# A change to a kernel

A Trainium2 kernel in raw Bass. Each change is traced through the code before it is run; then its result is given, and at the end why.

## The inputs

From the reference program:

~~~python
kernel_name = 'mk_decoder_preln_d1_seqx_r8_f0fbf6'
~~~

The reference program's inputs, by name, type and shape:

~~~text
x: float32 [4, 512, 128]
ctx_1024: float32 [4, 77, 128]
L0_attn_W_query: float32 [128, 128]
L0_attn_W_key: float32 [128, 128]
L0_attn_W_value: float32 [128, 128]
L0_xattn_fm_w: float32 [8, 8]
L0_xattn_fm_b: float32 [8]
L0_xattn_fc_w: float32 [128, 256]
L0_xattn_fc_b: float32 [128]
L0_ffn_Wqkv: float32 [6, 128, 3072]
L0_ffn_q_scale: float32 [6, 64]
L0_ffn_k_scale: float32 [6, 64]
L0_ffn_Wo: float32 [6, 1024, 128]
L0_ffn_ln_g: float32 [6, 128]
L0_ffn_ln_b: float32 [6, 128]
L0_ffn_W1: float32 [6, 128, 682]
L0_ffn_b1: float32 [6, 682]
L0_ffn_W2: float32 [6, 341, 128]
L0_ffn_b2: float32 [6, 128]
~~~

## The kernel

This version passes the check below. Parts that the changes do not touch are left out, as marked.

~~~python
from contextlib import ExitStack
import numpy as np
import concourse.bass as bass
from concourse import mybir
ALU = mybir.AluOpType
ACT = mybir.ActivationFunctionType
AX = mybir.AxisListType
F32 = mybir.dt.float32
F32R = mybir.dt.float32r
I32 = mybir.dt.int32
P = 128
D = 128
BATCH, SEQ = 4, 512
GPB = SEQ // P
DEPTH = 6
NIT = DEPTH * BATCH
HEADS, DH = 16, 64
INNER = HEADS * DH
WIN = 32
PAIRS = HEADS // 2
FF = 341
FCH = [(0, 128), (128, 128), (256, FF - 256)]
WPARTS = [INNER, INNER, INNER, 2 * FF]
WAT = [sum(WPARTS[:n]) for n in range(4)]
WCOLS = sum(WPARTS)
CTX = 77
XH, XE, XF = 16, 8, 16
ATT_SCALE = 1.0 / float(np.sqrt(128.0))
NEG = -1e30
RSQRT_MAGIC = float(0x5F3759DF)
LN_EPS = 1e-5
FFN_PLACES = {(0, 2): 0, (0, 3): 1, (2, 2): 2, (2, 4): 3, (2, 5): 4, (3, 1): 5, (3, 2): 6, (3, 3): 7, (3, 6): 8, (3, 5): 9}
FJOBS = 10
DMAS_FFN = 11
def rotary_tables():
    f = np.float32
    half = np.arange(0, DH, 2, dtype=f)
# ... lines 38 to 65 left out
def causal_mask():
    q = np.arange(P)[:, None]
    return np.where(np.arange(P)[None, :] <= q, 0.0, NEG).astype(np.float32)
def feature_heads():
    return (np.arange(P)[:, None] // XF == np.arange(XH // 2)[None, :]).astype(np.float32)
def feature_signs():
    return np.where(np.arange(P)[:, None] % XF < XE, 1.0, -1.0).astype(np.float32)
def cnt(it, per, c):
    return it * per + c
def need(eng, semaphore, value):
    if isinstance(value, int) and value <= 0:
        return
    eng.wait_ge(semaphore, value)
def rsqrt_guess(v, y, w):
    return v.tensor_scalar(y.bitcast(I32), w.bitcast(I32), -0.5, RSQRT_MAGIC, ALU.mult, ALU.add)
def rsqrt_step(v, n, y, w, t):
    if n == 0:
        return v.scalar_tensor_tensor(out=t, in0=y, scalar=-0.5, in1=y, op0=ALU.mult, op1=ALU.mult)
    if n == 1:
        return v.tensor_tensor(t, t, w, ALU.mult)
    return v.scalar_tensor_tensor(out=y, in0=t, scalar=1.5, in1=y, op0=ALU.add, op1=ALU.mult)
def bcast(ap, axis, n):
    u = ap.unsqueeze(axis)
    shape = list(u.shape)
    shape[axis] = n
    return u.broadcast_to(shape)
def rows(dram, n):
    return bass.AP(tensor=dram.tensor, offset=dram.offset, ap=[[0, n]] + [list(x) for x in dram.ap])
def decoder(nc, a, out):
    with ExitStack() as ctx:
        def sb(name, shape, dt=F32):
            return ctx.enter_context(nc.sbuf_tensor(name, shape, dt))
        k = dict(
            bank=[ctx.enter_context(nc.psum_tensor(f"bank{i}", [P, 512], F32)) for i in range(8)],
# ... lines 100 to 105 left out
            skip_d=nc.dram_tensor("skip", [P, BATCH * GPB * D], F32, kind="Internal").ap(),
            ident=sb("ident", [P, P]),
            mask=sb("mask", [P, 2, P]),
            w_hi=nc.dram_tensor("w_high", [DEPTH, P, WCOLS], F32, kind="Internal").ap(),
            w_lo=nc.dram_tensor("w_low", [DEPTH, P, WCOLS], F32, kind="Internal").ap(),
# ... lines 111 to 116 left out
def front(nc, part, a, k):
    bank, stream, ident, mask, rot = (k[n] for n in ("bank", "stream", "ident", "mask", "rot"))
    def sb(name, shape, dt=F32):
        return part.enter_context(nc.sbuf_tensor("front_" + name, shape, dt))
    def sem(name):
        return part.enter_context(nc.semaphore("front_" + name))
    T = BATCH * GPB
    NJ = XH // 4
    CW = 4 * CTX
    VW = 32
# ... lines 127 to 167 left out
    mv = sb("mv", [P, T, 2])
    lw = sb("lw", [P, 3, T])
# ... lines 170 to 179 left out
    s_sc, s_nm, s_pa, s_paT_p, s_paT = sem("scores_made"), sem("max_ready"), sem("p_ready"), sem("pT_made"), sem("pT_ready")
# ... lines 181 to 203 left out
    ALL_SMALL = 16 * (len(small) - 3 + NJ)
    x_d = a["x"].rearrange("b (j p) d -> p (b j) d", p=P)
    N = GPB * NJ
    with nc.Block() as block:
# ... lines 208 to 211 left out
            def split(layer):
                for c in range(4):
                    need(sp, s_low, 8 * layer + (2 * c - 6))
                    cols = slice(WAT[c], WAT[c] + WPARTS[c])
                    src = a["L0_ffn_Wqkv"][layer, :, cols] if c < 3 else a["L0_ffn_W1"][layer, :, :]
                    sp.dma_start(raw[:, cols], src).then_inc(s_raw[c], 16)
                for c in range(4):
                    sp.wait_ge(s_low, 8 * layer + (2 * c + 2))
                    cols = slice(WAT[c], WAT[c] + WPARTS[c])
                    sp.dma_start(k["w_hi"][layer, :, cols], high[:, cols].bitcast(F32)).then_inc(s_wst[c], 16)
                    sp.dma_start(k["w_lo"][layer, :, cols], low[:, cols].bitcast(F32)).then_inc(s_wst[c], 16)
# ... lines 223 to 244 left out
            def low_weights(layer, c, half):
                lo, hi = (0, 512) if half == 0 else (512, WPARTS[c])
                cols = slice(WAT[c] + lo, WAT[c] + hi)
                pool.wait_ge(s_high, 4 * layer + (c + 1))
                pool.tensor_tensor(low[:, cols], raw[:, cols], high[:, cols].bitcast(F32),
                                   ALU.subtract).then_inc(s_low, 1)
# ... lines 251 to 380 left out
            def round_weights(layer, c):
                act.wait_ge(s_raw[c], 16 * (layer + 1))
                need(act, s_wst[c], 32 * layer)
                cols = slice(WAT[c], WAT[c] + WPARTS[c])
                act.copy(high[:, cols], raw[:, cols]).then_inc(s_high, 1)
# ... lines 386 to 464 left out
        def _(dve):
            links = [0]
            def link(ins, wait=True):
                links[0] += 1
                ins.then_inc(s_link, 1)
                if wait:
                    dve.wait_ge(s_link, links[0])
            def drop_links():
                dve.wait_ge(s_link, links[0])
                dve.sem_inc(s_link, -links[0])
                links[0] = 0
            w, y, t = lw[:, 0, :], lw[:, 1, :], lw[:, 2, :]
            def statistics():
                for j in range(T):
                    link(dve.bn_stats(st[:, j, :], stream[:, j, :]), j == T - 1)
                for j in range(T):
                    link(dve.bn_aggr(mv[:, j, :], st[:, j, :]), j == T - 1)
                link(dve.tensor_scalar(w, mv[:, :, 1], LN_EPS, None, ALU.add))
                link(rsqrt_guess(dve, y, w))
                for _ in range(3):
                    for n in range(3):
                        link(rsqrt_step(dve, n, y, w, t))
                drop_links()
            def normalise_row(b):
                dve.nop(nofuse=True)
                for j in range(GPB):
                    i = b * GPB + j
                    last = dve.tensor_scalar(xn[:, j, :], stream[:, i, :], mv[:, i, 0:1], lw[:, 1, bass.ds(i, 1)],
                                             ALU.subtract, ALU.mult)
                last.then_inc(s_xn, 1)
# ... lines 495 to 497 left out
            with dve.Fori(0, BATCH) as b:
                def tile(j):
                    return stream[:, b * GPB + j, :]
# ... lines 501 to 508 left out
                for i in range(GPB):
# ... lines 510 to 512 left out
                    dve.scalar_tensor_tensor(out=tile(i), in0=bank[2 * (i % 2)][:, 0:P], scalar=ainv[:, i:i + 1],
                                             in1=tile(i), op0=ALU.mult, op1=ALU.add).then_inc(s_att, 1)
                drop_links()
            dve.wait_ge(s_att, T)
            statistics()
            with dve.Fori(0, BATCH) as b:
                def tile(j):
                    return stream[:, b * GPB + j, :]
# ... lines 521 to 525 left out
                last.then_inc(s_kx, 1)
                dve.tensor_tensor(zrow[:, :], bank[4][0:CTX, 2 * P:3 * P], fmrow[:, :], ALU.add).then_inc(s_zr, 1)
                for n in range(N + 9):
                    if n < N:
# ... lines 530 to 534 left out
                        dve.tensor_tensor(xd[:, n % 2, :].rearrange("p (h s) -> p h s", h=4), sc,
                                          bcast(xmax[:, n % 2, :], 2, CTX), ALU.subtract).then_inc(s_xd, 1)
                    if 1 <= n < N + 1:
                        m = n - 1
# ... lines 539 to 544 left out
                    if n >= 9 and (n - 9) % NJ == NJ - 1:
                        g = (n - 9) // NJ
                        dve.wait_ge(s_fc, cnt(b, GPB, g + 1))
                        link(dve.tensor_tensor(tile(g), bank[0][:, 0:D], tile(g), ALU.add))
                        dve.tensor_tensor(tile(g), tile(g), fcb[:, :], ALU.add).then_inc(s_xadd, 1)
                drop_links()
            dve.wait_ge(s_xadd, T)
# ... lines 552 to 555 left out
def stack(nc, part, a, k, out):
    bank, stream, ident, mask, rot = (k[n] for n in ("bank", "stream", "ident", "mask", "rot"))
    def sb(name, shape, dt=F32):
        return part.enter_context(nc.sbuf_tensor(name, shape, dt))
    def sem(name):
        return part.enter_context(nc.semaphore(name))
# ... lines 562 to 571 left out
    lnb = sb("lnb", [P, 1])
    b1c = sb("b1c", [P, 6])
    sq = sb("sq", [P, 2, 512])
    qk_c = sb("qk_c", [P, 2, 2, INNER])
    qk_s = sb("qk_s", [P, 2, INNER])
    ssq = sb("ssq", [P, 2, 2 * HEADS])
    nrm = sb("nrm", [P, 2, 2 * HEADS])
    ntmp = sb("ntmp", [P, 2 * HEADS])
    qT = sb("qT", [P, PAIRS, P])
    kT = sb("kT", [P, PAIRS, WIN + SEQ])
    v_own = sb("v_own", [P, GPB, INNER])
    v_back = sb("v_back", [P, GPB, INNER])
    smax = sb("smax", [P, 2, PAIRS])
    sdif = sb("sdif", [P, 2, 512])
# ... lines 586 to 591 left out
    f_x = sb("f_x", [P, GPB, D])
    f_xT = sb("f_xT", [P, SEQ + 1])
    f_n = sb("f_n", [P, GPB, D])
    f_nT = sb("f_nT", [P, SEQ], F32R)
    f_nT_lo = sb("f_nT_lo", [P, SEQ], F32R)
    f_v = sb("f_v", [P, 2, SEQ])
    f_h = sb("f_h", [P, 3, SEQ])
    st = sb("st", [P, GPB, 6])
    mv = sb("mv", [P, GPB, 2])
    lw = sb("lw", [P, 3, GPB])
    total = v_own[:, 0:2, :].rearrange("p a (b d) -> p (a b) d", d=D)
    names = dict(
        zeroed="edges_zeroed", wq_in="wq_in", wk_in="wk_in", wv_in="wv_in", wo_in="wo_in", wf_in="ffn_weights_in",
        xs_r="xs_ready", xt_p="xT_made", xt_r="xT_ready", xlo="x_low_ready", proj="proj_made", ab="cos_sin_ready", sqr="squares_ready",
        red="square_sums_ready", nr="norms_ready", rotd="rotated", qkn="qk_normed", v_r="values_ready",
        qkT_p="qkT_made", qkT_r="qkT_ready", sc="scores_made", sub="scores_read", dif="scores_less_max", ex="exp_ready", ps="prob_sums_ready",
        pn="prob_normed", pT_p="probT_made", pT_r="probT_ready", av="av_made", av_r="att_ready", aT_p="attT_made",
        aT_r="attT_ready", wo_p="attn_out_made", added="attn_added", fx="ffn_x_ready",
        f_p="ffn_made", f1="ffn_shifted_ready", f2="ffn_shiftedT_ready", f3="ffn_normed", f4="ffn_normedT_ready", f5="ffn_low_ready",
        fg="ffn_gate_ready", fv="ffn_value_ready", fh="ffn_hidden_ready", fadd="ffn_added", link="dve_chain",
        sum_r="out_summed", skip_in="skip_in", stored="out_stored")
    s = {key: sem(name) for key, name in names.items()}
    class Step:
        def __init__(self, it, j):
            self.it, self.j = it, j
        def on(self, off):
            return not isinstance(self.it, int) or 0 <= GPB * self.it + self.j + off < GPB * NIT
        def next(self):
            return Step(self.it, self.j + 1) if self.j < GPB - 1 else Step(self.it + 1, 0)
        def count(self, per, off, c):
            return self.it * (per * GPB) + (per * (self.j + off) + c)
        def idx(self, off):
            return (self.j + off) % GPB
        def slot(self, off):
            return (self.it * GPB + (self.j + off)) % (BATCH * GPB)
        def par(self, off):
            return (self.j + off) % 2
    def round_on(it, back):
        return not isinstance(it, int) or 0 <= it - back < NIT
    def weights_due(it, back, dmas):
        return ((it - back) // BATCH + 1) * (16 * dmas)
    shifted = [sem(f"values_shifted_{j}") for j in range(GPB)]
    def need_shifted(eng, q, off):
        row, j = (q.j + off) // GPB, (q.j + off) % GPB
        need(eng, shifted[j], (q.it + (row + 1)) * (16 if j == 0 else 32))
    w_d = {n: a["L0_ffn_" + n] for n in ("Wo", "ln_g", "ln_b", "b1", "W2", "b2")}
    NPROJ = 6
    FIRST_LOOP = 3
    def rounds(eng, body):
        for it in range(FIRST_LOOP):
            body(it)
        with eng.Fori(FIRST_LOOP, NIT - 1) as it:
            body(it)
        for it in (NIT - 1, NIT, NIT + 1):
            body(it)
    with nc.Block() as block:
        @block.sync
        def _(sp):
            def load(layer, part_no):
                cols = slice(INNER * part_no, INNER * (part_no + 1))
                for dst, src in ((w_hi, k["w_hi"]), (w_lo, k["w_lo"])):
                    sp.dma_start(dst[:, cols].bitcast(F32), src[layer, :, cols]).then_inc(s[("wq_in", "wk_in", "wv_in")[part_no]], 16)
            def load_wo(layer):
                sp.dma_start(wo[:, :, :], w_d["Wo"][layer, :, :].rearrange("(c p) d -> p c d", p=P)).then_inc(s["wo_in"], 16)
            def load_ffn(layer):
# ... lines 657 to 660 left out
                lo, m = FCH[2]
                sp.dma_start(w2[0:m, 2, :], w2_d[lo:lo + m, :]).then_inc(s["wf_in"], 16)
                def col(v):
                    return v.rearrange("(p o) -> p o", o=1)
# ... lines 665 to 667 left out
                for n in range(2):
                    sp.dma_start(b1c[:, 3 * n:3 * n + 2],
                                 b1[FF * n:FF * n + 2 * P].rearrange("(c p) -> p c", p=P)).then_inc(s["wf_in"], 16)
                    sp.dma_start(b1c[0:m, 3 * n + 2:3 * n + 3], col(b1[FF * n + lo:FF * n + lo + m])).then_inc(s["wf_in"], 16)
                sp.dma_start(w2[m:m + 1, 2, :], w_d["b2"][layer:layer + 1, :]).then_inc(s["wf_in"], 16)
            with nc.allow_non_contiguous_dma(reason="bias columns"):
# ... lines 674 to 677 left out
                def shift_values(it, j):
                    q = Step(it, j)
                    sp.wait_ge(s["v_r"], q.count(2, 0, 2))
                    if j > 0:
                        sp.dma_start(v_back[0:WIN, j, :], v_own[P - WIN:P, j - 1, :]).then_inc(shifted[j], 16)
                    sp.dma_start(v_back[WIN:P, j, :], v_own[0:P - WIN, j, :]).then_inc(shifted[j], 16)
                def load_next(layer, n):
                    sp.wait_ge(s["proj"], NPROJ * (BATCH * GPB * (layer + 1) - 1) + 2 * n + 2)
                    load(layer + 1, n)
# ... lines 687 to 711 left out
        def _(pe):
            front_job = [None]
            def shared_bank(reader, value):
                if front_job[0] is not None:
                    pe.wait_ge(*front_job[0])
                front_job[0] = (s[reader], value)
            def transpose_x(q):
                if not q.on(1):
                    return
                shared_bank("xt_r", q.count(1, 1, 1))
                pe.wait_ge(s["xlo"], q.count(1, 1, 1))
                for n in range(2):
                    last = pe.transpose(bank[7][:, P * n:P * n + P], xs_part[:, q.par(1), n, :].bitcast(F32), ident[:, :])
                last.then_inc(s["xt_p"], 1)
            def ffn_job(q, n):
# ... lines 727 to 746 left out
                elif n == 2:
                    pe.wait_ge(s["wf_in"], weights_due(q.it, 2, DMAS_FFN))
                    pe.wait_ge(s["f3"], row + 1)
                    for c in range(GPB):
                        last = pe.transpose(b7[:, P * c:P * c + P], f_n[:, c, :], ident[:, :])
# ... lines 752 to 768 left out
            def ffn_place(q, place):
                if (q.j, place) in FFN_PLACES:
                    ffn_job(q, FFN_PLACES[q.j, place])
            def transpose_qk(q, kind):
                for half in range(2):
                    if half == 0:
                        pe.wait_ge(s["qkn"], q.count(2, -2, kind + 1))
                    if kind == 0:
                        need(pe, s["pT_r"], q.count(2, -4, half + 1))
                    else:
                        pe.wait_ge(s["qkT_r"], q.count(4, -2, half + 1))
                    for c in range(4):
                        pair = 4 * half + c
                        last = pe.transpose(bank[2 + half][:, P * c:P * c + P],
                                            qk_c[:, q.par(-2), kind, P * pair:P * pair + P], ident[:, :])
                    last.then_inc(s["qkT_p"], 1)
            def scores(q, half):
                b = bank[4 + half]
                if half == 0:
                    need(pe, s["av_r"], q.count(2, -4, 2))
                else:
                    need(pe, s["sub"], q.count(2, -3, 2))
                pe.wait_ge(s["qkT_r"], q.count(4, -2, 3 + half))
                j = q.idx(-2)
                pe.nop(nofuse=True)
                for c in range(4):
                    pair = 4 * half + c
                    for w in range(4):
                        for hp in range(2):
# ... lines 798 to 800 left out
                            last = pe.matmul(
# ... lines 802 to 804 left out
                                start=True, stop=True)
                last.then_inc(s["sc"], 1)
            def transpose_prob(q, half):
                pe.wait_ge(s["pn"], q.count(2, -3, half + 1))
                if q.on(-4):
                    pe.wait_ge(s["aT_r"], q.count(2, -4, half + 1))
                else:
                    need(pe, s["qkT_r"], q.count(4, -2, 3 + half))
                for c in range(4):
                    last = pe.transpose(bank[2 + half][:, P * c:P * c + P],
                                        prob[:, q.par(-3), 512 * half + P * c:512 * half + P * c + P], ident[:, :])
                last.then_inc(s["pT_p"], 1)
            def attend(q, half):
                if half == 0:
                    b = bank[6]
                    need(pe, s["av_r"], q.count(2, -4, 1))
                else:
                    b = bank[4]
                    if q.on(-2):
                        pe.wait_ge(s["sub"], q.count(2, -2, 1))
                    else:
                        pe.wait_ge(s["av_r"], q.count(2, -4, 2))
                pe.wait_ge(s["pT_r"], q.count(2, -3, half + 1))
                pe.wait_ge(s["v_r"], q.count(2, -3, half + 1))
                need_shifted(pe, q, -3)
                pe.nop(nofuse=True)
# ... lines 831 to 842 left out
            def transpose_att(q, half):
                pe.wait_ge(s["av_r"], q.count(2, -4, half + 1))
                if q.on(-2):
                    pe.wait_ge(s["qkT_r"], q.count(4, -2, 3 + half))
                else:
                    need(pe, s["pT_r"], q.count(2, -4, half + 1))
                for c in range(4):
                    last = pe.transpose(bank[2 + half][:, P * c:P * c + P],
                                        att[:, 512 * half + P * c:512 * half + P * c + P], ident[:, :])
                last.then_inc(s["aT_p"], 1)
            def out_proj(q):
                shared_bank("added", q.count(1, -4, 1))
                pe.wait_ge(s["aT_r"], q.count(2, -4, 2))
                if q.j == 0:
                    pe.wait_ge(s["wo_in"], weights_due(q.it, 1, 1))
                for c in range(PAIRS):
                    last = pe.matmul(bank[7][:, 0:D], attT[:, c, :], wo[:, c, :], start=(c == 0), stop=(c == PAIRS - 1))
                last.then_inc(s["wo_p"], 1)
            def project(q, n):
# ... lines 862 to 874 left out
                pe.matmul(bank[n % 2][:, :], xT[:, 0, lo:lo + P], w_hi[:, col:col + 512],
                          start=False, stop=True).then_inc(s["proj"], 1)
            def body(it):
                first = Step(it, 0)
# ... lines 879 to 933 left out
        def _(act):
            def copy_x(q):
                if not q.on(2):
                    return
                need(act, s["xt_p"], q.count(1, 0, 1))
                act.copy(xs[:, q.par(2), :], stream[:, q.slot(2), :])
                act.copy(xs_part[:, q.par(2), 0, :], stream[:, q.slot(2), :]).then_inc(s["xs_r"], 1)
            def shift_x(q):
                if not q.on(1):
                    return
                act.wait_ge(s["xt_p"], q.count(1, 1, 1))
                need(act, s["proj"], q.count(NPROJ, -2, NPROJ))
                lo = P * q.idx(1)
                src = bank[7][:, 0:2 * P].rearrange("p (n t) -> p n t", n=2)
                act.copy(xT[0:64, :, lo:lo + P], src[0:64])
                act.copy(xT[64:P, :, lo + 1:lo + 1 + P], src[64:P]).then_inc(s["xt_r"], 1)
            def store_qkT(q, n):
                kind, half = n // 2, n % 2
                act.wait_ge(s["qkT_p"], q.count(4, -2, n + 1))
                need(act, s["sc"], q.count(2, -3, 2))
                src = bank[2 + half][:, :].rearrange("p (c t) -> p c t", c=4)
                if kind == 0:
                    dst = qT[:, 4 * half:4 * half + 4, :]
                else:
                    lo = WIN + P * q.idx(-2)
                    dst = kT[:, 4 * half:4 * half + 4, lo:lo + P]
                act.copy(dst, src).then_inc(s["qkT_r"], 1)
            def store_attT(q, half):
                act.wait_ge(s["aT_p"], q.count(2, -4, half + 1))
                need(act, s["wo_p"], q.count(1, -5, 1))
                act.copy(attT[:, 4 * half:4 * half + 4, :].rearrange("p c t -> p (c t)"),
                         bank[2 + half][:, :]).then_inc(s["aT_r"], 1)
            def store_probT(q, half):
                act.wait_ge(s["pT_p"], q.count(2, -3, half + 1))
                need(act, s["av"], q.count(2, -4, 2))
                act.copy(pT[:, 4 * half:4 * half + 4, :].rearrange("p c t -> p (c t)"),
                         bank[2 + half][:, :]).then_inc(s["pT_r"], 1)
            def exponentials(q, half):
                act.wait_ge(s["dif"], q.count(2, -2, half + 1))
                need(act, s["pT_p"], q.count(2, -4, half + 1))
                act.activation(prob[:, q.par(-2), 512 * half:512 * half + 512], sdif[:, half, :],
                               ACT.Exp).then_inc(s["ex"], 1)
            def store_att(q, half):
                act.wait_ge(s["av"], q.count(2, -3, half + 1))
                need(act, s["aT_p"], q.count(2, -4, half + 1))
                act.copy(att[:, 512 * half:512 * half + 512], bank[6 if half == 0 else 4][:, :]).then_inc(s["av_r"], 1)
            def squares(q, n):
                act.wait_ge(s["proj"], q.count(NPROJ, 0, n + 1))
                need(act, s["red"], q.count(4, 0, n - 1))
                act.activation(sq[:, n % 2, :], bank[n % 2][:, :], ACT.Square).then_inc(s["sqr"], 1)
            def store_values(q, n):
                act.wait_ge(s["proj"], q.count(NPROJ, 0, 5 + n))
                need(act, s["av"], q.count(2, -4, 2))
                need_shifted(act, q, -3)
                act.copy(v_own[:, q.idx(0), 512 * n:512 * n + 512], bank[n % 2][:, :]).then_inc(s["v_r"], 1)
# ... lines 989 to 1015 left out
            def ffn_place(q, place):
                if (q.j, place) in FFN_PLACES:
                    ffn_job(q, FFN_PLACES[q.j, place])
            def copy_row(it):
                if not round_on(it, 2):
                    return
                act.wait_ge(s["added"], (it - 1) * GPB)
                act.copy(f_x[:, :, :], stream[:, bass.ds(((it - 2) % BATCH) * GPB, GPB), :]).then_inc(s["fx"], 1)
            def body(it):
                copy_row(it)
# ... lines 1026 to 1077 left out
        def _(pool):
            def normalise(q, kind):
                pool.wait_ge(s["nr"], q.count(1, -1, 1))
                pool.wait_ge(s["rotd"], q.count(2, -1, kind + 1))
                x = qk_c[:, q.par(-1), kind, :].rearrange("p (h d) -> p h d", d=DH)
                pool.tensor_tensor(x, x, bcast(nrm[:, q.par(-1), HEADS * kind:HEADS * (kind + 1)], 2, DH),
                                   ALU.mult).then_inc(s["qkn"], 1)
            def low_x(q):
                if not q.on(1):
                    return
                pool.wait_ge(s["xs_r"], q.count(1, 1, 1))
                pool.tensor_tensor(xs_part[:, q.par(1), 1, :], xs[:, q.par(1), :],
                                   xs_part[:, q.par(1), 0, :].bitcast(F32), ALU.subtract).then_inc(s["xlo"], 1)
            def low_ffn(q):
                if not round_on(q.it, 2):
                    return
                pool.wait_ge(s["f4"], q.it - 1)
                pool.tensor_tensor(f_nT_lo[:, :],
                                   f_x[:, :, :].rearrange("p j d -> p (j d)"), f_nT[:, :].bitcast(F32),
                                   ALU.subtract).then_inc(s["f5"], 1)
            def ffn_product(q, c):
                if not round_on(q.it, 2):
                    return
                m = FCH[c][1]
                pool.wait_ge(s["fv"], (q.it - 2) * 3 + (c + 1))
                pool.tensor_tensor(f_h[0:m, c, :], f_h[0:m, c, :], f_v[0:m, c % 2, :], ALU.mult).then_inc(s["fh"], 1)
            def normalise_prob(q, half):
                pool.wait_ge(s["ps"], q.count(2, -2, half + 1))
                x = prob[:, q.par(-2), 512 * half:512 * half + 512].rearrange("p (c s) -> p c s", s=64)
                pool.tensor_tensor(x, x, bcast(pinv[:, half, :], 2, 64), ALU.mult).then_inc(s["pn"], 1)
            def rotate(q, kind):
                pool.wait_ge(s["ab"], q.count(4, 0, 2 * kind + 2))
                x = qk_c[:, q.par(0), kind, :]
                pool.tensor_tensor(x, x, qk_s[:, kind, :], ALU.add).then_inc(s["rotd"], 1)
            def body(it):
                for j in range(GPB):
                    q = Step(it, j)
                    low_x(q)
                    if q.on(-1):
                        normalise(q, 0)
                    if j == 3:
                        ffn_product(q, 0)
                    if q.on(-1):
                        normalise(q, 1)
                    if j == 2:
                        low_ffn(q)
                    if j == 3:
                        ffn_product(q, 1)
                    if q.on(0):
                        rotate(q, 0)
                        rotate(q, 1)
# ... lines 1129 to 1141 left out
        def _(dve):
            links = [0]
            def link(ins):
                links[0] += 1
                ins.then_inc(s["link"], 1)
                return links[0]
            def linked(n):
                dve.wait_ge(s["link"], n)
            norm_link = [0]
            def norm_step(q, n):
                if not q.on(-1):
                    return
                w, y = ssq[:, q.par(-1), :], nrm[:, q.par(-1), :]
                if n == 0:
                    dve.wait_ge(s["red"], q.count(4, -1, 4))
                    norm_link[0] = link(dve.tensor_scalar(w, w, 1e-24, None, ALU.max))
                    return
                linked(norm_link[0])
                if n == 1:
                    need(dve, s["qkn"], q.count(2, -3, 2))
                    norm_link[0] = link(rsqrt_guess(dve, y, w))
                    return
                ins = rsqrt_step(dve, (n - 2) % 3, y, w, ntmp[:, :])
                if n == 10:
                    ins.then_inc(s["nr"], 1)
                else:
                    norm_link[0] = link(ins)
            def score_mask(q, half):
                dve.wait_ge(s["sc"], q.count(2, -2, half + 1))
                need(dve, s["ex"], q.count(2, -3, half + 1))
                ins = dve.tensor_tensor(sdif[:, half, :].rearrange("p (c s) -> p c s", s=P),
                                        bank[4 + half][:, :].rearrange("p (c s) -> p c s", s=P),
                                        bcast(mask[:, 1 if q.idx(-2) == 0 else 0, :], 1, 4), ALU.add)
                ins.then_inc(s["sub"], 1)
            def score_max(q, half):
                dve.wait_ge(s["sub"], q.count(2, -2, half + 1))
                return link(dve.tensor_reduce(smax[:, half, :], sdif[:, half, :].rearrange("p (c s) -> p c s", s=64),
                                              AX.X, ALU.max))
            def score_sub(q, half, after):
                linked(after)
                x = sdif[:, half, :].rearrange("p (c s) -> p c s", s=64)
                dve.tensor_tensor(x, x, bcast(smax[:, half, :], 2, 64), ALU.subtract).then_inc(s["dif"], 1)
            def prob_sum(q, half):
                dve.wait_ge(s["ex"], q.count(2, -2, half + 1))
                x = prob[:, q.par(-2), 512 * half:512 * half + 512].rearrange("p (c s) -> p c s", s=64)
                return link(dve.tensor_reduce(psm[:, half, :], x, AX.X, ALU.add))
            def prob_inv(q, half, after):
                linked(after)
                need(dve, s["pn"], q.count(2, -3, half + 1))
                dve.reciprocal(pinv[:, half, :], psm[:, half, :]).then_inc(s["ps"], 1)
            def add_attention(q):
                dve.wait_ge(s["wo_p"], q.count(1, -4, 1))
                x = stream[:, q.slot(-4), :]
                dve.tensor_tensor(x, bank[7][:, 0:D], x, ALU.add).then_inc(s["added"], 1)
            def cos_part(q, n):
                kind, half = n // 2, n % 2
                dve.wait_ge(s["sqr"], q.count(4, 0, n + 1))
                need(dve, s["qkT_p"], q.count(4, -2, 2 * kind + 2))
                dve.tensor_tensor(
                    qk_c[:, q.par(0), kind, 512 * half:512 * half + 512].rearrange("p (h d) -> p h d", d=DH),
                    bank[n % 2][:, :].rearrange("p (h d) -> p h d", d=DH),
                    bcast(table(q, 2 * kind), 1, 8), ALU.mult)
            def sin_part(q, n):
                kind, half = n // 2, n % 2
                if half == 0:
                    need(dve, s["rotd"], q.count(2, -1, kind + 1))
                b = bank[n % 2][:, :].rearrange("p (h r d) -> p h r d", r=2, d=DH // 2)
                dst = qk_s[:, kind, 512 * half:512 * half + 512].rearrange("p (h r d) -> p h r d", r=2, d=DH // 2)
                dve.tensor_tensor(dst[:, :, ::-1, :], b,
                                  bcast(table(q, 2 * kind + 1).rearrange("p (r d) -> p r d", r=2), 1, 8),
                                  ALU.mult).then_inc(s["ab"], 1)
            def table(q, kind):
                layer = q.it // BATCH
                lo = (layer * 4 + kind) * (GPB * DH) + q.j * DH
                flat = rot[:, :, :, :].rearrange("p l k n -> p (l k n)")
                return flat[:, lo:lo + DH] if isinstance(lo, int) else flat[:, bass.ds(lo, DH)]
            def square_sum(q, n):
                dve.wait_ge(s["sqr"], q.count(4, 0, n + 1))
                dve.tensor_reduce(ssq[:, q.par(0), 8 * n:8 * n + 8],
                                  sq[:, n % 2, :].rearrange("p (h d) -> p h d", d=DH),
                                  AX.X, ALU.add).then_inc(s["red"], 1)
            def ffn_norm(q):
                if not (q.j == 1 and round_on(q.it, 2)):
                    return
                w, y, t = lw[:, 0, :], lw[:, 1, :], lw[:, 2, :]
                dve.wait_ge(s["f2"], q.it - 1)
                for j in range(GPB):
                    n = link(dve.bn_stats(st[:, j, :], f_x[:, j, :]))
                yield
                linked(n)
                for j in range(GPB):
                    n = link(dve.bn_aggr(mv[:, j, :], st[:, j, :]))
                yield
                linked(n)
                n = link(dve.tensor_scalar(w, mv[:, :, 1], LN_EPS, None, ALU.add))
                yield
                linked(n)
                n = link(rsqrt_guess(dve, y, w))
                yield
                for i in range(9):
                    linked(n)
                    n = link(rsqrt_step(dve, i % 3, y, w, t))
                    yield
                linked(n)
                for j in range(GPB):
                    last = dve.tensor_scalar(f_n[:, j, :], f_x[:, j, :], mv[:, j, 0:1], y[:, j:j + 1],
                                             ALU.subtract, ALU.mult)
                last.then_inc(s["f3"], 1)
                yield
            def add_ffn(row):
                dve.wait_ge(s["f_p"], row * FJOBS + FJOBS)
                x = stream[:, bass.ds((row % BATCH) * GPB, GPB), :]
                dve.tensor_tensor(x, bank[7][:, :].rearrange("p (j d) -> p j d", d=D), x, ALU.add).then_inc(s["fadd"], 1)
            def body(it):
                links[0] = 0
                for j in range(GPB):
# ... lines 1258 to 1268 left out
                            square_sum(q, n)
                        norm_step(q, 4 + 3 * n)
                        if j == 0 and n == 0 and round_on(it, 3):
                            add_ffn(it - 3)
                    for n in range(8, 11):
                        norm_step(q, n)
                    norm = ffn_norm(q)
                    if q.on(0):
                        for n in range(2, 4):
                            cos_part(q, n)
                            next(norm, None)
                            sin_part(q, n)
                            next(norm, None)
                            square_sum(q, n)
                            next(norm, None)
                    if q.on(-2):
                        score_mask(q, 0)
                        next(norm, None)
                        score_mask(q, 1)
                        next(norm, None)
                        m0 = score_max(q, 0)
                        next(norm, None)
                        m1 = score_max(q, 1)
                        next(norm, None)
                    if q.on(-2):
                        score_sub(q, 0, m0)
                        next(norm, None)
                        score_sub(q, 1, m1)
                        next(norm, None)
                    if q.on(-4):
                        add_attention(q)
                    if q.on(-2):
                        p0 = prob_sum(q, 0)
                        next(norm, None)
                        p1 = prob_sum(q, 1)
                        next(norm, None)
                        prob_inv(q, 0, p0)
                        prob_inv(q, 1, p1)
                    for _ in norm:
                        pass
                if links[0]:
                    linked(links[0])
                    dve.sem_inc(s["link"], -links[0])
            rounds(dve, body)
            add_ffn(NIT - 1)
            dve.wait_ge(s["fadd"], NIT)
            dve.wait_ge(s["skip_in"], 16)
            dve.tensor_tensor(total, total, stream[:, :, :], ALU.add).then_inc(s["sum_r"], 1)
_INS = ['x', 'ctx_1024', 'L0_attn_W_query', 'L0_attn_W_key', 'L0_attn_W_value', 'L0_xattn_fm_w', 'L0_xattn_fm_b',
        'L0_xattn_fc_w', 'L0_xattn_fc_b', 'L0_ffn_Wqkv', 'L0_ffn_q_scale', 'L0_ffn_k_scale', 'L0_ffn_Wo',
        'L0_ffn_ln_g', 'L0_ffn_ln_b', 'L0_ffn_W1', 'L0_ffn_b1', 'L0_ffn_W2', 'L0_ffn_b2']
_OUTS = [((4, 512, 128), 'float32')]
def kernel(**inputs):
# ... lines 1322 to 1327 left out
    for name in _INS:
        a = _np.ascontiguousarray(inputs[name])
        arrays[f"in_{name}_dram"] = a
        args[name] = nc.dram_tensor(f"in_{name}_dram", a.shape, _mybir.dt.from_np(a.dtype), kind="ExternalInput").ap()
    outs = []
    for i, (shape, dtype) in enumerate(_OUTS):
        dt = _mybir.dt.from_np(_np.dtype(dtype))
        outs.append(nc.dram_tensor(f"out_{i}_dram", shape, dt, kind="ExternalOutput").ap())
# ... lines 1336 to 1340 left out
~~~

## The check

Each version is built for the chip and then run in the instruction-level simulator with its race detector on. The run must end, and the outputs must be finite and agree with the reference within bounds. A version can fail by a data race, a semaphore race, a deadlock, NaN or inf, wrong values, a read of memory that it has not written, or a refusal by the build. The simulator fills memory that was never written with NaN and refuses most reads of bytes that still belong to an earlier tile. The race detector takes semaphore waits and drains, with what follows from them, as order. Queue order serves between TensorE's matmuls and transposes, except in the row-tile case below; on another engine it does not order a compute instruction's write after an earlier compute instruction's read, whatever the distance. It also counts as data races, when nothing orders them, two engines on one PSUM bank and 32-partition quadrant, reads included; two matmuls from different row tiles of one tiling mode into one bank and quadrant; and two Pool instructions in which different Q7 cores both read or both write the same 16 partitions, the cores being counted from each operand's start partition. A wait on an engine's compute instruction covers its earlier compute instructions. Most reads of SBUF or PSUM bytes last written under another tensor's name are refused, padding included.

## Change 1, to the kernel above

~~~diff
--- before.py
+++ after.py
@@ -83,6 +83,12 @@
         return v.scalar_tensor_tensor(out=t, in0=y, scalar=-0.5, in1=y, op0=ALU.mult, op1=ALU.mult)
     if n == 1:
         return v.tensor_tensor(t, t, w, ALU.mult)
+    return v.scalar_tensor_tensor(out=y, in0=t, scalar=1.5, in1=y, op0=ALU.add, op1=ALU.mult)
+def rsqrt_step_psum(v, n, y, w, t):
+    if n == 0:
+        return v.tensor_tensor(t, w, y, ALU.mult)
+    if n == 1:
+        return v.scalar_tensor_tensor(out=t, in0=t, scalar=-0.5, in1=y, op0=ALU.mult, op1=ALU.mult)
     return v.scalar_tensor_tensor(out=y, in0=t, scalar=1.5, in1=y, op0=ALU.add, op1=ALU.mult)
 def bcast(ap, axis, n):
     u = ap.unsqueeze(axis)
@@ -575,8 +581,7 @@
     qk_c = sb("qk_c", [P, 2, 2, INNER])
     qk_s = sb("qk_s", [P, 2, INNER])
     ssq = sb("ssq", [P, 2, 2 * HEADS])
-    nrm = sb("nrm", [P, 2, 2 * HEADS])
-    ntmp = sb("ntmp", [P, 2 * HEADS])
+    nrm = sb("nrm", [P, 2, 2 * HEADS + GPB])
     qT = sb("qT", [P, PAIRS, P])
     kT = sb("kT", [P, PAIRS, WIN + SEQ])
     v_own = sb("v_own", [P, GPB, INNER])
@@ -598,13 +603,14 @@
     f_h = sb("f_h", [P, 3, SEQ])
     st = sb("st", [P, GPB, 6])
     mv = sb("mv", [P, GPB, 2])
-    lw = sb("lw", [P, 3, GPB])
+    root_w = bank[6][:, 0:2 * HEADS + GPB]
+    root_t = bank[6][:, P:P + 2 * HEADS + GPB]
     total = v_own[:, 0:2, :].rearrange("p a (b d) -> p (a b) d", d=D)
     names = dict(
         zeroed="edges_zeroed", wq_in="wq_in", wk_in="wk_in", wv_in="wv_in", wo_in="wo_in", wf_in="ffn_weights_in",
         xs_r="xs_ready", xt_p="xT_made", xt_r="xT_ready", xlo="x_low_ready", proj="proj_made", ab="cos_sin_ready", sqr="squares_ready",
         red="square_sums_ready", nr="norms_ready", rotd="rotated", qkn="qk_normed", v_r="values_ready",
-        qkT_p="qkT_made", qkT_r="qkT_ready", sc="scores_made", sub="scores_read", dif="scores_less_max", ex="exp_ready", ps="prob_sums_ready",
+        qkT_p="qkT_made", qkT_r="qkT_ready", sc="scores_made", dif="scores_less_max", ex="exp_ready", ps="prob_sums_ready",
         pn="prob_normed", pT_p="probT_made", pT_r="probT_ready", av="av_made", av_r="att_ready", aT_p="attT_made",
         aT_r="attT_ready", wo_p="attn_out_made", added="attn_added", fx="ffn_x_ready",
         f_p="ffn_made", f1="ffn_shifted_ready", f2="ffn_shiftedT_ready", f3="ffn_normed", f4="ffn_normedT_ready", f5="ffn_low_ready",
@@ -628,6 +634,10 @@
             return (self.j + off) % 2
     def round_on(it, back):
         return not isinstance(it, int) or 0 <= it - back < NIT
+    def layer_norm_due(q):
+        return q.j == 1 and round_on(q.it, 2)
+    def roots(q):
+        return q.on(-1) or layer_norm_due(q)
     def weights_due(it, back, dmas):
         return ((it - back) // BATCH + 1) * (16 * dmas)
     shifted = [sem(f"values_shifted_{j}") for j in range(GPB)]
@@ -787,7 +797,7 @@
                 if half == 0:
                     need(pe, s["av_r"], q.count(2, -4, 2))
                 else:
-                    need(pe, s["sub"], q.count(2, -3, 2))
+                    need(pe, s["dif"], q.count(2, -3, 2))
                 pe.wait_ge(s["qkT_r"], q.count(4, -2, 3 + half))
                 j = q.idx(-2)
                 pe.nop(nofuse=True)
@@ -818,10 +828,12 @@
                 if half == 0:
                     b = bank[6]
                     need(pe, s["av_r"], q.count(2, -4, 1))
+                    if roots(q):
+                        pe.wait_ge(s["nr"], q.count(1, -1, 1))
                 else:
                     b = bank[4]
                     if q.on(-2):
-                        pe.wait_ge(s["sub"], q.count(2, -2, 1))
+                        pe.wait_ge(s["dif"], q.count(2, -2, 1))
                     else:
                         pe.wait_ge(s["av_r"], q.count(2, -4, 2))
                 pe.wait_ge(s["pT_r"], q.count(2, -3, half + 1))
@@ -1088,6 +1100,16 @@
                 pool.wait_ge(s["xs_r"], q.count(1, 1, 1))
                 pool.tensor_tensor(xs_part[:, q.par(1), 1, :], xs[:, q.par(1), :],
                                    xs_part[:, q.par(1), 0, :].bitcast(F32), ALU.subtract).then_inc(s["xlo"], 1)
+            def normalise_ffn(q):
+                if not layer_norm_due(q):
+                    return
+                pool.wait_ge(s["nr"], q.count(1, -1, 1) if q.on(-1) else GPB * NIT + (q.it - NIT + 1))
+                pool.nop(nofuse=True)
+                for j in range(GPB):
+                    last = pool.tensor_scalar(f_n[:, j, :], f_x[:, j, :], mv[:, j, 0:1],
+                                              nrm[:, q.par(-1), 2 * HEADS + j:2 * HEADS + j + 1],
+                                              ALU.subtract, ALU.mult)
+                last.then_inc(s["f3"], 1)
             def low_ffn(q):
                 if not round_on(q.it, 2):
                     return
@@ -1119,6 +1141,7 @@
                         ffn_product(q, 0)
                     if q.on(-1):
                         normalise(q, 1)
+                    normalise_ffn(q)
                     if j == 2:
                         low_ffn(q)
                     if j == 3:
@@ -1147,40 +1170,51 @@
                 return links[0]
             def linked(n):
                 dve.wait_ge(s["link"], n)
+            def attended(q):
+                made = q.count(2, -4, 1)
+                return min(made, 2 * GPB * NIT) if isinstance(made, int) else made
             norm_link = [0]
             def norm_step(q, n):
-                if not q.on(-1):
+                if not roots(q):
                     return
-                w, y = ssq[:, q.par(-1), :], nrm[:, q.par(-1), :]
+                lo = 0 if q.on(-1) else 2 * HEADS
+                hi = 2 * HEADS + (GPB if layer_norm_due(q) else 0)
+                w, t, y = root_w[:, lo:hi], root_t[:, lo:hi], nrm[:, q.par(-1), lo:hi]
                 if n == 0:
-                    dve.wait_ge(s["red"], q.count(4, -1, 4))
-                    norm_link[0] = link(dve.tensor_scalar(w, w, 1e-24, None, ALU.max))
+                    need(dve, s["av_r"], attended(q))
+                    if layer_norm_due(q):
+                        norm_link[0] = link(dve.tensor_scalar(root_w[:, 2 * HEADS:], mv[:, :, 1], LN_EPS, None, ALU.add))
+                    if q.on(-1):
+                        dve.wait_ge(s["red"], q.count(4, -1, 4))
+                        norm_link[0] = link(dve.tensor_scalar(root_w[:, 0:2 * HEADS], ssq[:, q.par(-1), :], 1e-24, None,
+                                                              ALU.max))
                     return
                 linked(norm_link[0])
                 if n == 1:
                     need(dve, s["qkn"], q.count(2, -3, 2))
+                    if layer_norm_due(q):
+                        need(dve, s["f3"], q.it - 2)
                     norm_link[0] = link(rsqrt_guess(dve, y, w))
                     return
-                ins = rsqrt_step(dve, (n - 2) % 3, y, w, ntmp[:, :])
+                ins = rsqrt_step_psum(dve, (n - 2) % 3, y, w, t)
                 if n == 10:
                     ins.then_inc(s["nr"], 1)
                 else:
                     norm_link[0] = link(ins)
             def score_mask(q, half):
                 dve.wait_ge(s["sc"], q.count(2, -2, half + 1))
-                need(dve, s["ex"], q.count(2, -3, half + 1))
-                ins = dve.tensor_tensor(sdif[:, half, :].rearrange("p (c s) -> p c s", s=P),
-                                        bank[4 + half][:, :].rearrange("p (c s) -> p c s", s=P),
-                                        bcast(mask[:, 1 if q.idx(-2) == 0 else 0, :], 1, 4), ALU.add)
-                ins.then_inc(s["sub"], 1)
-            def score_max(q, half):
-                dve.wait_ge(s["sub"], q.count(2, -2, half + 1))
-                return link(dve.tensor_reduce(smax[:, half, :], sdif[:, half, :].rearrange("p (c s) -> p c s", s=64),
+                x = bank[4 + half][:, :].rearrange("p (c s) -> p c s", s=P)
+                return link(dve.tensor_tensor(x, x, bcast(mask[:, 1 if q.idx(-2) == 0 else 0, :], 1, 4), ALU.add))
+            def score_max(q, half, after):
+                linked(after)
+                return link(dve.tensor_reduce(smax[:, half, :], bank[4 + half][:, :].rearrange("p (c s) -> p c s", s=64),
                                               AX.X, ALU.max))
             def score_sub(q, half, after):
                 linked(after)
-                x = sdif[:, half, :].rearrange("p (c s) -> p c s", s=64)
-                dve.tensor_tensor(x, x, bcast(smax[:, half, :], 2, 64), ALU.subtract).then_inc(s["dif"], 1)
+                need(dve, s["ex"], q.count(2, -3, half + 1))
+                dve.tensor_tensor(sdif[:, half, :].rearrange("p (c s) -> p c s", s=64),
+                                  bank[4 + half][:, :].rearrange("p (c s) -> p c s", s=64),
+                                  bcast(smax[:, half, :], 2, 64), ALU.subtract).then_inc(s["dif"], 1)
             def prob_sum(q, half):
                 dve.wait_ge(s["ex"], q.count(2, -2, half + 1))
                 x = prob[:, q.par(-2), 512 * half:512 * half + 512].rearrange("p (c s) -> p c s", s=64)
@@ -1220,34 +1254,17 @@
                 dve.tensor_reduce(ssq[:, q.par(0), 8 * n:8 * n + 8],
                                   sq[:, n % 2, :].rearrange("p (h d) -> p h d", d=DH),
                                   AX.X, ALU.add).then_inc(s["red"], 1)
-            def ffn_norm(q):
-                if not (q.j == 1 and round_on(q.it, 2)):
+            def ffn_statistics(q):
+                if not (q.j == 0 and round_on(q.it, 2)):
                     return
-                w, y, t = lw[:, 0, :], lw[:, 1, :], lw[:, 2, :]
+                need(dve, s["f3"], q.it - 2)
                 dve.wait_ge(s["f2"], q.it - 1)
                 for j in range(GPB):
                     n = link(dve.bn_stats(st[:, j, :], f_x[:, j, :]))
-                yield
                 linked(n)
                 for j in range(GPB):
                     n = link(dve.bn_aggr(mv[:, j, :], st[:, j, :]))
-                yield
                 linked(n)
-                n = link(dve.tensor_scalar(w, mv[:, :, 1], LN_EPS, None, ALU.add))
-                yield
-                linked(n)
-                n = link(rsqrt_guess(dve, y, w))
-                yield
-                for i in range(9):
-                    linked(n)
-                    n = link(rsqrt_step(dve, i % 3, y, w, t))
-                    yield
-                linked(n)
-                for j in range(GPB):
-                    last = dve.tensor_scalar(f_n[:, j, :], f_x[:, j, :], mv[:, j, 0:1], y[:, j:j + 1],
-                                             ALU.subtract, ALU.mult)
-                last.then_inc(s["f3"], 1)
-                yield
             def add_ffn(row):
                 dve.wait_ge(s["f_p"], row * FJOBS + FJOBS)
                 x = stream[:, bass.ds((row % BATCH) * GPB, GPB), :]
@@ -1272,40 +1289,26 @@
                             add_ffn(it - 3)
                     for n in range(8, 11):
                         norm_step(q, n)
-                    norm = ffn_norm(q)
                     if q.on(0):
                         for n in range(2, 4):
                             cos_part(q, n)
-                            next(norm, None)
                             sin_part(q, n)
-                            next(norm, None)
                             square_sum(q, n)
-                            next(norm, None)
                     if q.on(-2):
-                        score_mask(q, 0)
-                        next(norm, None)
-                        score_mask(q, 1)
-                        next(norm, None)
-                        m0 = score_max(q, 0)
-                        next(norm, None)
-                        m1 = score_max(q, 1)
-                        next(norm, None)
-                    if q.on(-2):
+                        k0 = score_mask(q, 0)
+                        k1 = score_mask(q, 1)
+                        m0 = score_max(q, 0, k0)
+                        m1 = score_max(q, 1, k1)
                         score_sub(q, 0, m0)
-                        next(norm, None)
                         score_sub(q, 1, m1)
-                        next(norm, None)
                     if q.on(-4):
                         add_attention(q)
                     if q.on(-2):
                         p0 = prob_sum(q, 0)
-                        next(norm, None)
                         p1 = prob_sum(q, 1)
-                        next(norm, None)
                         prob_inv(q, 0, p0)
                         prob_inv(q, 1, p1)
-                    for _ in norm:
-                        pass
+                    ffn_statistics(q)
                 if links[0]:
                     linked(links[0])
                     dve.sem_inc(s["link"], -links[0])
~~~

### Trace

1. The diff in order.
 - `rsqrt_step_psum` is new: `t=w*y`, `t=t*-0.5*y`, `y=(t+1.5)*y`.
 - `nrm` grows to 36 columns per parity; `ntmp` and the stack's `lw` go.
 - `root_w` is bank 6 columns 0..35, `root_t` is bank 6 columns 128..163.
 - Semaphore `sub` goes.
 - `layer_norm_due` and `roots` are new.
 - `scores` half 1 and `attend` half 1 wait on `dif`; `attend` half 0 also waits on `nr`.
 - Pool gains `normalise_ffn`, which now increments `f3`.
 - `norm_step` works in bank 6 and includes the layer norm at j=1.
 - `score_mask` adds in place in banks 4 and 5; `score_max` and `score_sub` read there.
 - `ffn_norm` becomes `ffn_statistics` at j=0; the body drops the generator.

2. Operand legality.
 - `t=w*y` has `w` in PSUM and `y` in SBUF. The next step has `t` in PSUM and `y` in SBUF, and the last writes SBUF. The Trainium skill's PSUM page allows VectorE one PSUM tensor input, and each instruction has exactly one.
 - PSUM writes are fp32. The guess reads `w` as int32 and writes `y` in SBUF.
 - `score_mask` has the bank plus an SBUF mask; `score_sub` has the bank plus `smax`.
 - Pool's `normalise_ffn` touches only `f_n`, `f_x`, `mv`, `nrm`, all SBUF, with two fp32 `[P,1]` scalars.
 Nothing here is illegal.

3. The algebra: -0.5·w·y·y+1.5, then times y, is the same Newton step. With w=1e-24, y is near 1e12 and w·y near 1e-12, so nothing overflows. The layer norm's `w` is variance plus `LN_EPS` in columns 32..35, as before.

4. Can DVE's roots meet PE or ACT on bank 6?
 - The printed users are `attend` half 0 (writes) and `store_att` half 0 (reads).
 - Tile step 1: `attended` = 2(1-4)+1 = -5, no wait, and no `attend` has run. Steps 2 and 3 are alike.
 - `attend` at step 3 waits `nr >= 3`, the third root's last instruction. `store_att` then makes `av_r` 1.
 - Root step 4 waits `av_r >= 1`; `attend` step 4 waits `nr >= 4`. The alternation is strict.
 - Middle, it=10, j=1 (step 41): the root waits `av_r >= 75`, the half-0 increment of tile 37, attended at step 40. `attend` 41 waits `nr >= 41`.
 Since `nr` is on n=10, DVE's last bank 6 access in the step, it covers all earlier ones.

5. The tail counts.
 - Steps 1..96 give `nr` = 96. At it=24, j=1, `on(-1)` is false but `layer_norm_due` holds: `nr` = 97. At it=25, j=1: 98.
 - Pool's formula gives 96+1=97 and 96+2=98.
 - `attend` at it=24, j=1 waits 24·4+0+1=97. At j=2 `roots` is false, so no wait; its bank order comes from the preceding `attend`.
 - `attended` at it=25, j=1 is 195, capped to 192, the total of `av_r`. That waits out the last `store_att`.
 - There `lo=32`, so only columns 32..35 are used, written at n=0.
 No wait exceeds its supply.

6. Does the added `nr` wait close a cycle?
 - `nr(q)` needs DVE's early part of step q, which is interleaved with `cos_part` 0 and 1 and hence PE's `project(q,0)` and `(q,1)`. A cycle arises if `attend(q,0)` precedes those on PE.
 - PE's step order is partly left out. `transpose_prob(q)` waits `aT_r` of this step's `transpose_att`, which waits `qkT_r` of this step's kind 1. So `attend(q,0)`, needing `pT_r` of that, comes late in the step; `attend(q,1)` needs `dif` of step q, behind `cos_part` 2 and 3. What is printed favours the projections first, without showing every line.
 - In the other direction, DVE's root q needs `store_att` of step q-1, whose chain uses DVE steps up to q-1 only. No printed cycle appears.

7. DVE hazards inside the root chain.
 - n=10 reads `root_t` and increments `nr`, not `link`. The next write of `root_t` is step q+1, n=2, after `linked` on that step's n=0, whose wait covers the earlier n=10.
 - `root_w` is rewritten at n=0 after its last read at n=8, which n=9's `linked` covered.
 - With two n=0 instructions the later link value covers both.
 - `ssq` is read at n=0 and linked at n=1, before `square_sum` reuses that parity next step.
 - `nrm` columns 0..31 are guarded by `qkn`; columns 32..35 (parity always 0) by `f3 >= it-2`.

8. The mask in PSUM.
 - `score_mask` waits `sc`; `score_max` is linked to it; `score_sub` is linked to the max and waits `ex` before overwriting `sdif`.
 - Bank 5: `scores(q,1)` waits `dif` through half 1 of the previous tile. Bank 4: `attend(q,1)` waits `dif` half 0 of the current tile, then the next `scores` waits `av_r`.
 - Is step 3's `scores` half 0, whose `av_r` count is negative, ordered after `score_sub` of step 2? It waits `qkT_r` of tile 1, an ACT increment in step 3. ACT's exponentials of step 2 waited `dif` for both halves; provided they stand in step 2 of the partly hidden body, as their offsets indicate, the wait covers them.

9. Layer norm data.
 - `ffn_statistics` waits `f2 >= it-1` at the end of j=0. Jobs 0 and 1 sit at places (0,2) and (0,3), in that same step, needing nothing of DVE step 1 on the printed lines.
 - `mv` is rewritten after `f3 >= it-2`, so after Pool's previous read; the aggregate is linked before j=1.
 - Pool reads `mv` and `nrm` after `nr`. `f_x` reaches it through `f2`, DVE, `nr`.
 - `f_n` rewriting: PE's job 2 of the last round precedes this round's jobs and thus `f2`, hence `nr`.
 - `f3` counts one per round, so PE's `row + 1` still fits; Pool's `low_ffn` at j=2 follows.

10. `links[0]` restarts each body, and the drain before `sem_inc` stays, with only DVE waiting on it. `attend`'s matmul flags are left out; a first matmul with `start` overwrites DVE's leftovers, and the skill states that VectorE writes do not change the written bits, so the same bits meet it as before.

11. The riskiest new access is DVE's root work in bank 6 beside attention. It is closed by `pe.wait_ge(s["nr"], q.count(1, -1, 1))` on one side and `need(dve, s["av_r"], attended(q))` on the other, and the tail counts fit. What remains is PE's hidden order, a possible deadlock, and any hidden use of bank 6. The forecast is that it passes.

Verdict before the run: it passes the check (chance of passing: 82 in 100).

### Result

The version deadlocked.

~~~text
DeadlockException: Deadlock detected!
simulate(): machine quiescent with 20 timeline(s) still parked — deadlock:
  core 0 I-11051: parked on SemWait { wait: SyncWait { sync_type: semaphore, id: 173, ant_name: Some("qk_normed"), wait_mode: sem_ge_imm, wait_value: Some(198), wait_reg: None }, receive_overhead_ns: 11 }
  core 0 I-2093: parked on SemWait { wait: SyncWait { sync_type: semaphore, id: 202, ant_name: Some("out_summed"), wait_mode: sem_ge_imm, wait_value: Some(1), wait_reg: None }, receive_overhead_ns: 0 }
  core 0 I-7110: parked on SemWait { wait: SyncWait { sync_type: semaphore, id: 194, ant_name: Some("ffn_normed"), wait_mode: sem_ge_imm, wait_value: Some(24), wait_reg: None }, receive_overhead_ns: 29 }
  core 0 I-8714: parked on SemWait { wait: SyncWait { sync_type: semaphore, id: 191, ant_name: Some("ffn_made"), wait_mode: sem_ge_imm, wait_value: Some(233), wait_reg: None }, receive_overhead_ns: 8 }
[cut]
~~~

## Trying a fix

The message, cut at its end, shows `qk_normed` awaited at 198. That is the DVE line `need(dve, s["qkn"], q.count(2, -3, 2))` at it=25, j=1: 25·8 + 2·(1-3) + 2 = 198. Pool's `normalise` increments it twice for each of 96 tiles, so it ends at 192. The old `norm_step` returned there because `q.on(-1)` is false; the change's `if not roots(q):` lets the last layer norm in. That root never reaches `nr` 98, so Pool cannot raise `f3` to 24, PE's `row + 1` for row 23. The `ffn_made` wait for 233 and `out_summed` presumably follow from it. A repair can drop this wait where no q/k norms are rewritten: there `lo` is 32, and columns 32..35 are guarded by `f3`. `attended` is already capped; the `red` wait is already conditional.

~~~diff
--- before.py
+++ after.py
@@ -1192,5 +1192,6 @@
                 linked(norm_link[0])
                 if n == 1:
-                    need(dve, s["qkn"], q.count(2, -3, 2))
+                    if q.on(-1):
+                        need(dve, s["qkn"], q.count(2, -3, 2))
                     if layer_norm_due(q):
                         need(dve, s["f3"], q.it - 2)
~~~

At it=24 and it=25, j=1, the root no longer waits on `qkn` and writes only columns 32..35, which `f3` at 22 and 23 protects. `nr` then reaches 97 and 98 and `f3` 24, as Pool and PE expect. Loop iterations keep the wait, since `on` is true for a symbolic round. The remaining risk is a race that the deadlock hid, or a left-out line using bank 6; neither shows in the printed counts. Chance of passing: 86 in 100.

The patched version passed the check.

The run confirms that the wait for 198 alone held the machine: with it conditional, the run ends and every check holds. The patched version was not run on a chip. The patch cures the fault and gives up no overlap and no part of the change. It also skips the wait for 190 at it=24, which would have been met. Tying `ffn_made` to this root rests partly on left-out lines, as "presumably" allows.

## Why change 1 failed

The rule comes from the code: a `wait_ge` above all that a semaphore is ever given never ends, so a counted wait may run only in trips whose count its producer reaches.

Before the change the line sat behind `if not q.on(-1): return`; its last use, at it=24, j=0, asked for 188. A chip would hang too, since the Trainium skill's hang page names unsatisfiable semaphore waits as a usual cause.

The trace in hindsight. Step 5 went wrong. It recounted `nr` and `av_r` for the tail and closed with "No wait exceeds its supply", but `norm_step` also has a counted wait on `qkn` that it never evaluated there. Step 7 named that wait only as a guard, "`nrm` columns 0..31 are guarded by `qkn`", without its value at it=25.

The cap `min(made, 2 * GPB * NIT)` in `attended` pointed at the place: step 5 itself found 195 against a supply of 192 there, and the same substitution in `q.count(2, -3, 2)` shows the excess.

Step 5's `nr` = 98 is therefore not reached before the repair, and step 9's "`f3` counts one per round" fails for the last round. Step 6 sought only cycles between engines, whereas this wait asks for more than its only producer, `normalise`, ever adds. Step 11's "the tail counts fit" repeats the error. Step 8 also calls the `av_r` count of step 3's `scores` half 0 negative; it is 2·(3-4)+2 = 0, which `need` skips as well, so its conclusion is not affected.

To carry over. When a change lets a function run in extra trips, such as those past the last tile, evaluate every counted wait inside it for those trips and compare each value with that semaphore's total increments, not only the waits the change adds.
